# A change to a kernel

A Trainium2 kernel in raw Bass for eight cores. Each change is traced through the code before it is run; then its result is given, and at the end why.

## The inputs

From the reference program:

~~~python
kernel_name = 'mk_conv_preact_d2_conv_nhwc192_r2_f5de6b'
~~~

The reference program's inputs, by name, type and shape, before any split over the cores:

~~~text
x: float32 [16, 32, 32, 96]
L0_conv_Wq: float32 [96, 8, 32]
L0_conv_bq: float32 [8, 32]
L0_conv_Wk: float32 [98, 8, 32]
L0_conv_bk: float32 [8, 32]
L0_conv_Wv: float32 [98, 8, 32]
L0_conv_bv: float32 [8, 32]
L0_conv_Wo: float32 [8, 32, 96]
L0_conv_bo: float32 [96]
L1_conv_A: float32 [96, 96]
L1_conv_Bv: float32 [96]
L1_conv_Cv: float32 [96]
L1_conv_Dv: float32 [96]
L1_conv_res_scale: float32 [1]
~~~

## The kernel

This version passes the check below. Parts that the changes do not touch are left out, as marked.

~~~python
import concourse.bass as bass
from concourse import mybir
from contextlib import ExitStack
def after(eng, semaphore, count):
    if count > 0:
        eng.wait_ge(semaphore, count)
def scan_pieces(chunks, length, groups, ends_first):
    pieces, place, last = [], {}, length - 1
    def piece(name, powers, c0, c1, j, shift, src_j, *needs):
        place[name] = len(pieces)
        pieces.append((powers, c0, c1, j, shift, src_j, max([place[n] + 1 for n in needs], default=0)))
    def inside(c):
        return f"inside{next(n for n, (c0, c1) in enumerate(groups) if c0 <= c < c1)}.{last}"
    def end(c, powers):
        before = inside(0) if c == 1 else f"end{c - 1}"
# ... lines 16 to 33 left out
def conv_attention_scan(nc, ins, out, shape, heads, depth, groups):
    B, H, W, C = shape
    f32 = mybir.dt.float32
    ALU, ACT, AX = mybir.AluOpType, mybir.ActivationFunctionType, mybir.AxisListType
    P = 128
    N_TOK = H * W
    HP, WP = H + 2, W + 2
    BR, BC = 4, 8
    KR, KC = BR + 2, BC + 2
    NB, NQ, NK, KPAD = W // BC, BR * BC, KR * KC, 64
    STRIPS = H // BR
    SLOTS = B * STRIPS
    HG = heads // 2
    QC = NB * NQ
    CA = C + 3
    NSEQ = H + W + 2
    CHUNK = 4
# ... lines 51 to 53 left out
    NJ = N_TOK // P
    K_ROWS = [[(0, 6), (6, 8), (14, 10), (24, 10)], [(0, 10), (10, 12), (22, 12)]]
    VALUE_BUFS = 3
    V_ROWS, V_PAIRS = [(0, 12), (12, 24), (24, HP)], NB // 2
    V_KEYS = KC * max(r1 - r0 for r0, r1 in V_ROWS)
    WIN_SLOTS = [-1, 0, 3, 7, 8, 10]
    V_SLOTS = [0, 1, 1, 2, 4, 5, 7, 8, 9, 10, 11, 12]
# ... lines 61 to 64 left out
    y_v = out.rearrange("b h w c -> b (h w c)").rearrange("b (p n) -> b p n", p=P)
    PLACES = ("early", "mid", "late", "end")
    JOBS = {(-1, n): job for n, job in enumerate([("XT", 0, 0), ("XT", 0, 1), ("G1", 0), ("K", 0, 0, 0), ("K", 0, 0, 1)])}
    JOBS |= {(0, "early"): ("K", 0, 1, 0), (0, "mid"): ("K", 0, 1, 1), (1, "mid"): ("K", 0, 2, 0), (2, "early"): ("K", 0, 2, 1),
             (2, "end"): ("XT", 1, 0), (3, "early"): ("XT", 1, 1), (3, "late"): ("K", 0, 3, 0), (4, "early"): ("K", 0, 3, 1),
             (5, "mid"): ("G1", 1), (7, "early"): ("K", 1, 0, 0), (7, "mid"): ("K", 1, 0, 1),
# ... lines 71 to 95 stand in the diff
        wo = sb("wo", [P, 2, C])
        rows_in = sb("rows_in", [2, heads * depth + W + H])
        wv_rows, pos = rows_in[:, 0:heads * depth], rows_in[:, heads * depth:]
        wv_pos = sb("wv_pos", [P, 2, 2])
        drift = sb("drift", [2, C])
        lines = sb("lines", [C, W + H])
# ... lines 102 to 105 left out
        POWER = {1: A1, 2: A2, 3: A3, 4: A4}
        vecs = sb("vecs", [C, 5])
        bvec, cvec, dvec, res_vec, bovec = (vecs[:, n:n + 1] for n in range(5))
        drvec, minus_b = made_vecs[:, 0:1], made_vecs[:, 1:2]
        by_token = sb("by_token", [P, 2, NJ * C])
# ... lines 111 to 117 stand in the diff
        q_sb = sb("q_sb", [P, 2, 2, QC])
        DS = depth + 1
        v_tok = sb("v_tok", [P, 2, NB, 2, HG, DS])
        v_sb = sb("v_sb", [P, VALUE_BUFS, NB, 2, HG, DS])
        mx = sb("mx", [P, 2, heads])
        rsum = sb("rsum", [P, 2, heads])
        probs = sb("probs", [P, 2, heads, KPAD])
        pt_sb = sb("pt_sb", [P, 2, HG, NB, NQ])
# ... lines 126 to 128 left out
        STATS2 = 4
        stats2 = sb("stats2", [C, 2, STATS2, 6])
        gn2 = sb("gn2", [C, 2, 4])
# ... lines 132 to 138 left out
        gain = sb("gain", [C, 2, 2])
        direct = sb("direct", [C, 2, 2, H])
        weighed_lines = sb("weighed_lines", [C, 2, H])
# ... lines 142 to 151 stand in the diff
        def count(s, g):
            return s + 1 + (g or 0)
        def heads_of(g):
# ... lines 155 to 172 stand in the diff
        turned, ot_ready = sem("turned"), sem("ot_ready")
        projected, x1_ready, q_done, q_ready = (sem(n) for n in ("projected", "x1_ready", "q_done", "q_ready"))
        v_done, v_ready = sem("v_done"), sem("v_ready")
        win_ready = sem("win_ready")
        v_loaded = [sem(f"v_loaded{n}") for n in range(VALUE_BUFS)]
        xp_ready, res_ready, scale2 = (sem(n) for n in ("xp_ready", "res_ready", "scale2"))
        stats1_done, guarded1, rstd1 = (sem(n) for n in ("stats1_done", "guarded1", "rstd1"))
        stats2_done, averaged2, guarded2, rstd2 = (sem(n) for n in ("stats2_done", "averaged2", "guarded2", "rstd2"))
        members_made = sem("members_made")
        g2_done = sem("g2_done")
# ... lines 183 to 195 left out
        y_ready = [sem("y_ready0"), sem("y_ready1")]
        y_pool = sem("y_pool")
        out_done = [sem("out_done0"), sem("out_done1")]
# ... lines 199 to 213 stand in the diff
        def key_part(i, part, keys):
            r0, n = K_ROWS[i][part]
            return keys.rearrange("p (r w) -> p r w", w=WP)[:, r0:r0 + n, :]
        def key_bank(i, part, bank):
            n = K_ROWS[i][part][1]
            return bank[:, 0:n * WP].rearrange("p (r w) -> p r w", w=WP)
        def value_parts(s):
            i, n = divmod(s, STRIPS)
            parts = [(len(V_ROWS) * i + g, max(r0, BR * n), min(r1, BR * n + KR)) for g, (r0, r1) in enumerate(V_ROWS)]
            return [p for p in parts if p[1] < p[2]]
        def loads_of(s):
            return 16 * sum(2 * len(value_parts(n)) for n in range(s % VALUE_BUFS, s + 1, VALUE_BUFS))
        def groups_at(slot):
# ... lines 227 to 238 stand in the diff
            return state[:, i].rearrange("c a j n -> c (a j) n")[:, t0:t1, W:W + H]
        def diagonal(i, k):
            return state[:, i].rearrange("c a j n -> c (a j) n")[:, :, W + H + k]
        POOL_CHUNKS = [[(0, 4), (4, 8)], [(0, 2), (2, 4), (4, 6)]]
        DVE_CHUNKS = (6, 8)
        POOL_ROWS = H // 2
# ... lines 245 to 278 left out
        def _(sp):
            sp.dma_start(ident, ins["constants"][:, 0:P]).then_inc(norm_in, 16)
            half = slice(NJ // 2 * C, NJ * C)
            sp.dma_start(by_token[:, 0, half], x_v[0][:, half]).then_inc(x_halves[1], 16)
            sp.dma_start(weights[:, :, :].rearrange("c k n -> c (k n)"), ins["weights"]).then_inc(weights_in, 16)
            sp.dma_start(xp[C:CA, 0, :], ins["pos_k"]).then_inc(pos_in[0], 16)
            sp.dma_start(rows_in[:, :], ins["rows"]).then_inc(drift_in, 16)
            sp.dma_start(wo[:, :, :].rearrange("p g c -> p (g c)"), ins["wo"]).then_inc(drift_in, 16)
            sp.dma_start(fixed_in[:, P:], ins["constants"][:, P:]).then_inc(mask_in, 16)
            sp.dma_start(vecs[:, :], ins["vectors"]).then_inc(scan_in, 16)
            sp.dma_start(powers[:, A1, :], ins["A"]).then_inc(scan_in, 16)
            sp.dma_start(by_token[:, 1, :], x_v[1]).then_inc(x_loaded, 16)
            sp.dma_start(xp[C:CA, 1, :], ins["pos_k"]).then_inc(pos_in[1], 16)
            def load_values(s):
                after(sp, pv_done, s - VALUE_BUFS + 1)
                for g, r0, r1 in value_parts(s):
                    sp.wait_ge(v_ready, V_PAIRS * (g + 1))
                    n, first = divmod(s, STRIPS)[1], V_ROWS[g % len(V_ROWS)][0]
                    dst, src = KC * (r0 - BR * n), KC * (r0 - first)
                    for e in range(2):
                        sp.dma_start(v_sb[KPAD * e + dst:KPAD * e + dst + KC * (r1 - r0), s % VALUE_BUFS, :, e].rearrange("k b j d -> k b (j d)"),
                                     v_tok[src:src + KC * (r1 - r0), g % 2, :, e].rearrange("k b j d -> k b (j d)")).then_inc(v_loaded[s % VALUE_BUFS], 16)
            sp.wait_ge(values_zeroed, 1)
            sp.wait_ge(ones_made, 1)
            for s in range(SLOTS):
                load_values(s)
            for i in range(2):
                for u in range(2):
                    sp.wait_ge(out_copied[i], u + 1)
                    half = slice(NJ // 2 * C * u, NJ // 2 * C * (u + 1))
                    sp.dma_start(y_v[i][:, half], by_token[:, i, half]).then_inc(stored, 16)
            sp.wait_ge(stored, 16 * 4)
        @block.tensor
        def _(pe):
            def scores(s):
# ... lines 314 to 345 stand in the diff
                i, part = divmod(g, len(V_ROWS))
                r0, r1 = V_ROWS[part]
                after(pe, v_ready, m)
                pe.wait_ge(win_ready, g + 1)
                for t in range(2):
                    dst = v_ps[0:KC * (r1 - r0), heads * depth * t:heads * depth * (t + 1)].rearrange("k (e j d) -> k e j d", e=2, d=depth)
                    done = nc.tensor.matmul(dst, xw[:, g % 2, 2 * pair + t, 0:KC * (r1 - r0)], wv.rearrange("c (j e d) -> c e j d", e=2, d=depth),
                                            start=True, stop=True)
                done.then_inc(v_done, 1)
            def transposes(s, g=None):
# ... lines 356 to 362 stand in the diff
                done.then_inc(transposed, 1)
            def weighted(s, g=None):
                pe.wait_ge(v_loaded[s % VALUE_BUFS], loads_of(s))
# ... lines 366 to 371 stand in the diff
                    for b in range(NB):
                        done = nc.tensor.matmul(o_bank(g)[NQ * b:NQ * b + NQ, 2 * DS * j:2 * DS * (j + 1)],
                                                pt_sb[:, s % 2, j, b, :], v_sb[:, s % VALUE_BUFS, b, :, j, :], start=True, stop=True)
                done.then_inc(pv_done, 1)
            def turn(s, g=None):
# ... lines 377 to 389 stand in the diff
                        pe.wait_ge(ot_ready, s + 1 + half)
                    done = nc.tensor.matmul(proj_bank(s), wo[:, half, :], ot_sb[:, s % 2, half, :],
                                            start=(half == 0), stop=(half == 1))
                done.then_inc(projected, 1)
            def group_statistics(bank, stats):
                stats = stats[:, :, :].rearrange("c k n -> c (k n)")
                n = stats.shape[1]
                for m in range(MEMBERS):
                    done = nc.tensor.matmul(bank[0:C, n * m:n * m + n], members[:, m, :], stats, start=True, stop=True)
                return done
            def run_job(job):
                bank = BANK_OF.get(job, job_ps)
                if job[0] == "XT":
                    i, u = job[1:]
                    for j in range(NJ // 2):
                        jj = u * (NJ // 2) + j
# ... lines 406 to 412 stand in the diff
            def job_slot(s, where):
                job = JOBS.get((s, where))
# ... lines 415 to 427 stand in the diff
                    pe.wait_ge(stats1_done, 2 * (i + 1))
                elif job[0] == "G2":
                    pe.wait_ge(stats2_done, STATS2 * (i + 1))
                elif job[0] == "K":
                    pe.wait_ge(xp_ready, 2 * i + 2)
                run_job(job)
            def power_round(r):
                if r:
                    pe.wait_ge(power_made, r)
                else:
                    pe.wait_ge(scan_in, SCAN_IN)
                for n, (_, left, right) in enumerate(ROUNDS[r]):
                    dst = scan_ps[0:C, C * n:C * n + C]
                    if left is None:
                        done = nc.tensor.transpose(dst, powers[:, right, :], ident[0:C, 0:C])
# ... lines 443 to 445 left out
            def scan_product(i, p):
# ... lines 447 to 458 left out
                for j, power in enumerate(terms):
                    done = nc.tensor.matmul(scan_bank(i, p)[:, :, j, :], powers[:, POWER[power], :], state[:, i, c0 - shift:c1 - shift, src_j, :],
                                            start=True, stop=True)
                done.then_inc(scan_mm[i], 1)
            def out_transposes(i, u):
                pe.wait_ge(y_ready[i], u + 1)
                after(pe, y_pool, i * u)
                for j in range(NJ // 2):
                    done = nc.tensor.transpose(OUT_BANKS[i][u][:, C * j:C * j + C], y_cm[:, i, u * (NJ // 2) + j, :], ident[0:C, 0:C])
                done.then_inc(out_done[i], 1)
            def keep_busy(n, bank):
                for _ in range(n):
                    nc.tensor.matmul(bank[:, 0:P], blank[:, :], blank[:, :], start=True, stop=True)
            pe.wait_ge(blank_zeroed, 1)
            keep_busy(7, pt_ps)
            pe.wait_ge(norm_in, 16)
            for u in range(2):
# ... lines 476 to 488 stand in the diff
            for g in range(2):
                done = nc.tensor.matmul(scan_ps[0:2, 0:C], wv_pos[:, g, :], wo[:, g, :], start=(g == 0), stop=(g == 1))
            done.then_inc(drift_done, 1)
            keep_busy(1, pt_ps)
            pe.wait_ge(weights_in, 16)
            pe.wait_ge(pos_in[0], 16)
            pe.wait_ge(borders_zeroed, 1)
            pe.wait_ge(xp_ready, 1)
            run_job(("K", 0, 0, 0))
# ... lines 498 to 504 stand in the diff
                scores(s)
                for k in pieces_at(s, 1):
# ... lines 507 to 513 left out
                for k in pieces_at(s, 2):
                    scan_product(0, k)
# ... lines 516 to 521 stand in the diff
                for m in pairs_at(s)[-1:]:
                    values(m)
                if 1 <= s < LAST:
                    transposes(s - 1)
                for k in pieces_at(s, 3):
                    scan_product(0, k)
# ... lines 528 to 535 stand in the diff
                    turn(s - 2)
                job_slot(s, "end")
                if POWER_SLOT <= s < POWER_SLOT + len(ROUNDS):
                    power_round(s - POWER_SLOT)
            weighted(LAST - 1)
# ... lines 541 to 546 left out
            turn(LAST, 0)
            scan_product(0, next(rest))
            turn(LAST, 1)
            project(LAST - 1)
# ... lines 551 to 559 stand in the diff
            for u in range(2):
                out_transposes(0, u)
            keep_busy(6, scan_ps)
# ... lines 563 to 565 left out
        def _(act):
            def windows(g):
                i, part = divmod(g, len(V_ROWS))
                r0, r1 = V_ROWS[part]
# ... lines 570 to 572 left out
                src = bass.AP(tensor=first.tensor, offset=first.offset, ap=[first.ap[0], [BC, NB], [WP, r1 - r0], [1, KC]])
                nc.scalar.activation(xw[:, g % 2, :, 0:KC * (r1 - r0)].rearrange("p b (r w) -> p b r w", w=KC), src, ACT.Copy).then_inc(win_ready, 1)
            def exps(s, g=None):
                act.wait_ge(shifted, count(s, g))
                pr = probs[:, s % 2, heads_of(g), 0:NK]
                nc.scalar.activation(pr, pr, ACT.Exp, scale=SCALE).then_inc(exped, 1)
# ... lines 579 to 585 stand in the diff
                readers = [s for s in range(SLOTS) if g - 2 in [part[0] for part in value_parts(s)]]
                for s in readers[-VALUE_BUFS:]:
                    act.wait_ge(v_loaded[s % VALUE_BUFS], loads_of(s))
                act.wait_ge(v_done, m + 1)
                nc.scalar.activation(v_tok[0:n, g % 2, 2 * pair:2 * pair + 2].rearrange("k b e j d -> k (b e j) d")[:, :, 0:depth],
                                     v_ps[0:n, :].rearrange("k (h d) -> k h d", d=depth), ACT.Copy)\
                    .then_inc(v_ready, 1)
            def pt_copy(s, g=None):
                after(act, pv_done, s - 1)
                act.wait_ge(transposed, count(s, g))
# ... lines 596 to 598 left out
            def ot_copy(s, g=None):
                after(act, projected, s - 1)
                act.wait_ge(turned, count(s, g))
                h0, h1 = (0, 2) if g is None else (g, g + 1)
                nc.scalar.activation(ot_sb[:, s % 2, h0:h1].rearrange("p g q -> p (g q)"), ot_bank(g)[:, QC * h0:QC * h1], ACT.Copy).then_inc(ot_ready, 1)
            def drain_job(job):
                bank = BANK_OF.get(job, job_ps)
                act.wait_ge(job_done, done_at(job))
                if job[0] == "XT":
# ... lines 608 to 630 stand in the diff
                tokens = x1[:, i, :].rearrange("c (h w) -> c w h", w=W)
                nc.scalar.activation(rows(i, t0, t1), tokens[:, t0:t1], ACT.Identity, bias=b_bv[:, i, :], scale=s_bv[:, i, :])\
                    .then_inc(in_act[i], 1)
            def own_part(i):
                act.wait_ge(gain_ready, i + 1)
                nc.scalar.activation(own[:, i, :], x1[:, i, :], ACT.Identity, bias=gain[:, i, 1:2], scale=gain[:, i, 0:1]).then_inc(own_ready[i], 1)
            def weigh_down(i, c0, c1):
                act.wait_ge(scan_add[i], pieces_through(PIECES[i], c1 - 1))
                after(act, down_pool[0], i * len(POOL_CHUNKS[0]))
                dst = weighed[:, 0, chunk_rows(c0, c1)].rearrange("c (h w) -> c h w", w=W)
                nc.scalar.activation(dst, down(i, c0, c1), ACT.Copy, scale=cvec).then_inc(down_weighed[i], 1)
            def weigh_along(i, c0, c1):
                act.wait_ge(scan_add[i], len(PIECES[i]) if c1 == CHUNKS else pieces_through(PIECES[i], c1 - 1))
                after(act, y_ready[0], 2 * i)
                dst = weighed[:, 1, :].rearrange("c (h w) -> c h w", w=W)[:, :, CHUNK * c0:CHUNK * c1]
                nc.scalar.activation(dst, along(i, c0, c1), ACT.Copy, scale=cvec).then_inc(along_weighed[i], 1)
            def out_copy(i, u):
                act.wait_ge(out_done[i], u + 1)
                n = NJ // 2 * C
# ... lines 650 to 682 stand in the diff
                if s >= 3:
                    ot_copy(s - 3)
                if s == SCAN_FROM:
                    scan_inputs(0, 0, HALF)
                    scan_inputs(0, HALF, H)
# ... lines 688 to 727 left out
                    out_copy(i, u)
        @block.vector
# ... lines 730 to 737 stand in the diff
                after(dve, shifted, s - 1)
                nc.vector.tensor_reduce(mx[:, s % 2, heads_of(g)], probs[:, s % 2, heads_of(g), 0:NK], AX.X, ALU.max).then_inc(maxed, 1)
            def normalize_heads(s, g=None):
                order = "p (h d) -> p h d"
                by_heads = o_bank(g)[:, 0:heads * DS].rearrange(order, d=DS)[:, heads_of(g)]
                dve.wait_ge(pv_done, count(s, g))
                nc.vector.reciprocal(rsum[:, s % 2, heads_of(g)].unsqueeze(2), by_heads[:, :, depth:DS]).then_inc(recipd, 1)
                after(dve, turned, s - 1)
                dve.wait_ge(recipd, count(s, g))
# ... lines 747 to 759 left out
            def moments2(i, k):
                n = N_TOK // STATS2
                dve.wait_ge(x1_ready, STRIPS * i + (k + 1) * STRIPS // STATS2)
                nc.vector.bn_stats(stats2[:, i, k, :], x1[:, i, n * k:n * k + n]).then_inc(stats2_done, 1)
            def group_moments(gn, bank, parts, averaged, made):
                nc.vector.bn_aggr(gn[:, 0:2], bank[0:C, 0:MEMBERS * parts * 6]).then_inc(averaged[0], 1)
                dve.wait_ge(*averaged)
                nc.vector.tensor_scalar(gn[:, 2:3], gn[:, 1:2], EPS, None, ALU.add).then_inc(made, 1)
            def normalize(i, part):
                r0, r1 = NORM_ROWS[part]
                dve.wait_ge(rstd1, i + 1)
                nc.vector.tensor_scalar(xp_img[i][0:C, 1 + r0:1 + r1, 1:W + 1], x_cm[:, W * r0:W * r1].rearrange("c (h w) -> c h w", w=W),
                                        gn1[:, 0:1], gn1[:, 3:4], ALU.subtract, ALU.mult).then_inc(xp_ready, 1)
            def drain_keys(job):
# ... lines 774 to 794 stand in the diff
                dve.wait_ge(rstd2, i + 1)
                nc.vector.scalar_tensor_tensor(b_bv[:, i, :], gn[:, 3:4], minus_b, mean2[:, i, :], ALU.mult, ALU.mult)
                nc.vector.tensor_tensor(s_bv[:, i, :], gn[:, 3:4], bvec, ALU.mult)
                nc.vector.tensor_tensor(s_dr[:, i, :], gn[:, 3:4], drvec, ALU.mult).then_inc(scale2, 1)
# ... lines 799 to 803 left out
            def scan_sum(i, p):
                dve.wait_ge(scan_mm[i], p + 1)
                terms, c0, c1, j = PIECES[i][p][:4]
                dst = state[:, i, c0:c1, j:j + len(terms), :]
# ... lines 808 to 822 left out
            def add_down(i, c0, c1):
                dve.wait_ge(scan_add[i], pieces_through(PIECES[i], c1 - 1))
                dve.wait_ge(own_ready[i], 1)
                part = own[:, i, chunk_rows(c0, c1)].rearrange("c (h w) -> c h w", w=W)
                nc.vector.scalar_tensor_tensor(part, down(i, c0, c1), cvec, part, ALU.mult, ALU.add).then_inc(down_dve, 1)
            def finish(u):
                dve.wait_ge(lines_added[1], 2)
                dve.wait_ge(along_weighed[1], len(ALONG_CHUNKS[1]) - 1 + u)
                part = slice(0, H if u == 0 else POOL_ROWS)
                nc.vector.tensor_tensor(y_half(1, u)[:, part], half_of(weighed[:, 1, :], u)[:, part], half_of(own[:, 1, :], u)[:, part], ALU.add)\
                    .then_inc(y_ready[1], 1)
            def power_copy(r):
                dve.wait_ge(power_done, r + 1)
                first, n = ROUNDS[r][0][0], len(ROUNDS[r])
# ... lines 837 to 858 stand in the diff
                for p in pieces_at(s, 0):
# ... lines 860 to 866 stand in the diff
                    dve.wait_ge(borders_zeroed, 2)
                    normalize(1, 0)
# ... lines 869 to 899 left out
                if s == 4:
                    nc.vector.tensor_tensor(drvec, dvec, res_vec, ALU.add)
                    nc.vector.tensor_scalar(minus_b, bvec, -1.0, None, ALU.mult).then_inc(dr_made, 1)
# ... lines 903 to 910 left out
            add_residual(LAST - 1)
            add_residual(LAST)
# ... lines 913 to 919 stand in the diff
                scan_inputs(1, CHUNK * c0, CHUNK * c1)
                if n == 0:
                    nc.vector.tensor_scalar(diagonal(1, 1), x1[:, 1, LINES[1]], mean2[:, 1, :], s_bv[:, 1, :], ALU.subtract, ALU.mult)\
# ... lines 923 to 935 left out
        def _(pool):
# ... lines 937 to 958 left out
            def add_lines(source):
                for k, line in enumerate(LINES):
                    nc.gpsimd.tensor_tensor(own[:, 0, line], own[:, 0, line], source[:, k, :], ALU.add).then_inc(lines_added[0], 1)
            def finish(u):
                pool.wait_ge(along_weighed[0], len(ALONG_CHUNKS[0]))
                pool.wait_ge(lines_added[0], 4)
# ... lines 965 to 978 stand in the diff
            nc.gpsimd.memset(xp[0:C, 1, :], 0.0).then_inc(borders_zeroed, 1)
            nc.gpsimd.memset(v_tok[:, :, :, :, :, depth:DS], 1.0).then_inc(ones_made, 1)
            nc.gpsimd.memset(v_sb[:, :, :, :, :, :], 0.0).then_inc(values_zeroed, 1)
            shift(0)
            pool.wait_ge(lines_made, 1)
            of_columns, of_rows = lines[:, 0:W].unsqueeze(1), lines[:, W:W + H].unsqueeze(2)
            nc.gpsimd.tensor_tensor(fixed[:, :].rearrange("c (h w) -> c h w", w=W), of_columns.broadcast_to([C, H, W]),
                                    of_rows.broadcast_to([C, H, W]), ALU.add).then_inc(fixed_made, 1)
            pool.wait_ge(fixed_made, 1)
            for s in range(1, SLOTS):
                for g in halves(s):
# ... lines 990 to 998 stand in the diff
                if s == 6:
                    residual(1)
                if s == LAST:
# ... lines 1002 to 1004 left out
                if s == NORM2_SLOT + 1:
                    pool.wait_ge(guarded2, 1)
# ... lines 1007 to 1036 left out
    mask = _np.full((br * bc, pad), -1e30)
    mask[:, :kr * kc] = _np.where(near.reshape(br * bc, kr * kc), 0, -1e30)
    rows, cols = _np.meshgrid(_np.arange(-1, h + 1) - (h - 1) / 2, _np.arange(-1, w + 1) - (w - 1) / 2, indexing="ij")
# ... lines 1040 to 1053 left out
    heads, depth = given["L0_conv_bq"].shape
# ... lines 1055 to 1059 left out
    wv, wo = given["L0_conv_Wv"].reshape(-1, hd), given["L0_conv_Wo"].reshape(2, hd // 2, c)
# ... lines 1061 to 1076 left out
~~~

## The check

Each version is built for the chip and then run in the instruction-level simulator with its race detector on. The run must end, and the outputs must be finite and agree with the reference within bounds. A version can fail by a data race, a semaphore race, a deadlock, NaN or inf, wrong values, a read of memory that it has not written, or a refusal by the build. The simulator fills memory that was never written with NaN and refuses most reads of bytes that still belong to an earlier tile.

## Change 1, to the kernel above

~~~diff
--- before.py
+++ after.py
@@ -71,25 +71,24 @@
              (8, "early"): ("K", 1, 1, 0), (8, "mid"): ("K", 1, 1, 1), (10, "early"): ("K", 1, 2, 0), (10, "mid"): ("K", 1, 2, 1),
              (11, "early"): ("G2", 0)}
     ORDER = sorted(JOBS, key=lambda at: (at[0], PLACES.index(at[1]) if at[0] >= 0 else at[1]))
-    def drains(job):
-        if job[:3] == ("K", 0, 0):
-            return 0
-        return 2 if job[0] == "K" else 1
+    def drained_by_act(job):
+        return job[0] == "XT" or (job[0] == "K" and job[3] == 0)
     def done_at(job):
         return [JOBS[at] for at in ORDER].index(job) + 1
-    def drained_at(job, this=1):
-        return sum(drains(JOBS[at]) for at in ORDER[:done_at(job) - 1 + this])
+    def drains_to(job):
+        return sum(drained_by_act(JOBS[at]) == drained_by_act(job) for at in ORDER[:done_at(job)])
     ctx = ExitStack()
     with ctx:
         def sb(name, dims, dt=f32):
             return ctx.enter_context(nc.sbuf_tensor(name, dims, dt))
-        def pb(name):
-            return ctx.enter_context(nc.psum_tensor(name, [P, 512], f32))
+        def pb(name, banks=1):
+            return ctx.enter_context(nc.psum_tensor(name, [P, 512 * banks], f32))
         def sem(name):
             return ctx.enter_context(nc.semaphore(name))
         fixed_in = sb("fixed_in", [P, P + KPAD])
         ident = fixed_in[:, 0:P]
         members = sb("members", [C, MEMBERS, C])
+        parity = sb("parity", [P, 2])
         mask = fixed_in[:, P:P + NK].unsqueeze(1).broadcast_to([P, heads, NK])
         weights = sb("weights", [CA, 3, heads * depth])
         wk, wq, wv = (weights[:, n, :] for n in range(3))
@@ -111,7 +110,7 @@
         x_cm = sb("x_cm", [C, N_TOK])
         xp = sb("xp", [CA, 2, HP * WP])
         x_res = sb("x_res", [C, 2, N_TOK])
-        k_bd = sb("k_bd", [P, 2, 2, HG, HP * WP])
+        k_bd = sb("k_bd", [P, 2, 2, 2, HP * WP])
         stats1 = sb("stats1", [C, 2, 6])
         gn1 = sb("gn1", [C, 4])
         xw = sb("xw", [CA, 2, NB, V_KEYS])
@@ -142,10 +141,11 @@
         own = sb("own", [C, 2, N_TOK])
         weighed = sb("weighed", [C, 2, N_TOK])
         y_cm = sb("y_cm", [C, 2, NJ, P])
-        score_ps, pt_ps, o_ps, ot_ps, scan_ps, qo_ps, v_ps, job_ps = (
-            pb(n) for n in ("score_ps", "pt_ps", "o_ps", "ot_ps", "scan_ps", "qo_ps", "v_ps", "job_ps"))
-        SCAN_BANKS = [[scan_ps], [v_ps, score_ps, ot_ps]]
-        OUT_BANKS = [[job_ps, pt_ps], [qo_ps, o_ps]]
+        score_ps = pb("score_ps", 2)
+        score_banks = [score_ps[:, 0:512], score_ps[:, 512:1024]]
+        pt_ps, op_ps, qt_ps, scan_ps, v_ps, job_ps = (pb(n) for n in ("pt_ps", "op_ps", "qt_ps", "scan_ps", "v_ps", "job_ps"))
+        SCAN_BANKS = [[scan_ps], [v_ps, score_banks[0], qt_ps, score_banks[1]]]
+        OUT_BANKS = [[job_ps, pt_ps], [qt_ps, op_ps]]
         LAST = SLOTS - 1
         def halves(s):
             return (0, 1) if s == LAST else (None,)
@@ -155,18 +155,22 @@
             return slice(0, heads) if g is None else slice(HG * g, HG * g + HG)
         def pairs_of(g):
             return range(HG) if g is None else range(HG // 2 * g, HG // 2 * (g + 1))
-        def score_bank(g):
-            return v_ps if g == 1 else score_ps
+        def scores_of(g):
+            banks = score_ps[:, :].rearrange("p (r h k) -> p r h k", r=2, k=KPAD)[:, :, 0:HG, 0:NK]
+            return banks if g is None else banks[:, g:g + 1]
+        def by_bank(ap, g):
+            n = 2 if g is None else 1
+            return ap.rearrange("p (r h) k -> p r h k", r=n)
         def pt_bank(g):
             return job_ps if g == 1 else pt_ps
         def o_bank(g):
-            return o_ps if g is None else score_bank(g)
+            return op_ps if g is None else score_banks[g]
         def ot_bank(g):
-            return ot_ps if g is None else pt_bank(g)
+            return qt_ps[:, 2 * QC:4 * QC] if g is None else pt_bank(g)
         def proj_bank(s):
-            return o_ps[0:C, 0:QC] if s == LAST else qo_ps[0:C, 2 * QC:3 * QC]
+            return v_ps[0:C, 0:QC] if s in (LAST - 2, LAST) else op_ps[0:C, 3 * QC:4 * QC]
         NORM_ROWS = [(0, 2 * BR + 1), (2 * BR + 1, H)]
-        BANK_OF = {("XT", 0, 1): score_ps, ("K", 0, 0, 1): pt_ps, ("K", 0, 1, 1): scan_ps} | {("K", 1, part, 1): scan_ps for part in range(len(K_ROWS[1]))}
+        BANK_OF = {("XT", 0, 1): score_banks[0], ("K", 0, 0, 1): pt_ps, ("K", 0, 1, 1): scan_ps} | {("K", 1, part, 1): scan_ps for part in range(len(K_ROWS[1]))}
         masked, scored, maxed, shifted, exped, recipd = (sem(n) for n in ("masked", "scored", "maxed", "shifted", "exped", "recipd"))
         ones_made = sem("ones_made")
         transposed, pt_ready, pv_done, o_ready = (sem(n) for n in ("transposed", "pt_ready", "pv_done", "o_ready"))
@@ -199,15 +203,14 @@
         out_copied = [sem("out_copied0"), sem("out_copied1")]
         stored = sem("stored")
         power_done, power_made = sem("power_done"), sem("power_made")
-        first_keys = [sem("first_keys0"), sem("first_keys1")]
-        job_done, job_drained = sem("job_done"), sem("job_drained")
+        job_done, act_drained, dve_drained = sem("job_done"), sem("act_drained"), sem("dve_drained")
+        parity_made = sem("parity_made")
         x_halves, x_loaded = [sem("x_halves0"), sem("x_halves1")], sem("x_loaded")
         norm_in, mask_in, weights_in, drift_in, scan_in = (sem(n) for n in ("norm_in", "mask_in", "weights_in", "drift_in", "scan_in"))
         pos_in = [sem("pos_in0"), sem("pos_in1")]
         values_zeroed, pads_zeroed, borders_zeroed = (sem(n) for n in ("values_zeroed", "pads_zeroed", "borders_zeroed"))
         blank_zeroed = sem("blank_zeroed")
         DRIFT_IN, SCAN_IN = 32, 32
-        keys_zeroed = [sem("keys_zeroed0"), sem("keys_zeroed1")]
         drift_done, drift_made, lines_made, fixed_made = (sem(n) for n in ("drift_done", "drift_made", "lines_made", "fixed_made"))
         dr_made = sem("dr_made")
         xp_img = [xp[:, i, :].rearrange("p (h w) -> p h w", w=WP) for i in range(2)]
@@ -227,12 +230,12 @@
             return [g for g in range(len(WIN_SLOTS)) if WIN_SLOTS[g] == slot]
         def pairs_at(slot):
             return [m for m in range(len(V_SLOTS)) if V_SLOTS[m] == slot]
-        def act_heads(job):
-            if job == ("K", 0, 1, 1):
-                return HG - 1
-            return HG // 2 if job[1] == 0 else HG - 1 - job[3]
+        def drained(job):
+            return act_drained if drained_by_act(job) else dve_drained
         def by_head(scores):
             return scores.rearrange("p (h k) -> p h k", k=KPAD)
+        def columns_of(weight, hg):
+            return weight.rearrange("c (r g n) -> c g r n", r=2, g=2)[:, hg]
         def columns(i, t0, t1):
             return state[:, i].rearrange("c a j n -> c (a j) n")[:, t0:t1, 0:W]
         def rows(i, t0, t1):
@@ -314,32 +317,26 @@
                 i, n = divmod(s, STRIPS)
                 pe.wait_ge(q_ready, s + 1)
                 after(pe, masked, s)
-                if s == LAST:
-                    pe.wait_ge(v_ready, len(V_SLOTS))
                 needed = next(p for p, (r0, rows_) in enumerate(K_ROWS[i]) if BR * n + KR <= r0 + rows_)
-                pe.wait_ge(job_drained, drained_at(("K", i, needed, 1)))
                 for hg in range(2):
-                    if s == 0:
-                        pe.wait_ge(first_keys[hg], 2)
-                    for b in range(NB):
-                        keys = k_bd[:, i, hg].rearrange("p h (r w) -> p h r w", w=WP)
-                        keys = keys[:, :, BR * n:BR * n + KR, BC * b:BC * b + KC]
-                        bank = score_bank(hg) if s == LAST else score_ps
-                        dst = bank[NQ * b:NQ * b + NQ, 256 * hg:256 * hg + 256]
-                        dst = by_head(dst)[:, :, 0:NK].rearrange("p h (r w) -> p h r w", w=KC)
-                        done = nc.tensor.matmul(dst, q_sb[:, s % 2, hg, NQ * b:NQ * b + NQ], keys, start=True, stop=True)
-                    if hg in halves(s):
-                        done.then_inc(scored, 1)
-                if s != LAST:
-                    done.then_inc(scored, 1)
+                    pe.wait_ge(drained(("K", i, needed, hg)), drains_to(("K", i, needed, hg)))
+                    for r in range(2):
+                        part = slice(2 * depth * r, 2 * depth * (r + 1))
+                        for b in range(NB):
+                            keys = k_bd[part, i, hg].rearrange("p h (r w) -> p h r w", w=WP)
+                            keys = keys[:, :, BR * n:BR * n + KR, BC * b:BC * b + KC]
+                            dst = score_banks[r][NQ * b:NQ * b + NQ, 2 * KPAD * hg:2 * KPAD * (hg + 1)]
+                            dst = by_head(dst)[:, :, 0:NK].rearrange("p h (r w) -> p h r w", w=KC)
+                            done = nc.tensor.matmul(dst, q_sb[part, s % 2, hg, NQ * b:NQ * b + NQ], keys, start=True, stop=True)
+                done.then_inc(scored, 1)
             def queries(s):
                 i, n = divmod(s, STRIPS)
-                after(pe, x1_ready, s - 4)
+                after(pe, ot_ready, s - 3)
                 pe.wait_ge(xp_ready, 2 * i + (1 if n < 2 else 2))
                 src = xp_img[i][:, 1 + BR * n:1 + BR * n + BR, 1:W + 1].rearrange("p r (b c) -> p b r c", c=BC)
                 for hg in range(2):
-                    dst = qo_ps[:, QC * hg:QC * hg + QC].rearrange("p (b r c) -> p b r c", b=NB, c=BC)
-                    done = nc.tensor.matmul(dst, wq[:, P * hg:P * hg + P], src, start=True, stop=True)
+                    dst = qt_ps[:, QC * hg:QC * hg + QC].rearrange("p (b r c) -> p b r c", b=NB, c=BC)
+                    done = nc.tensor.matmul(dst, columns_of(wq, hg), src, start=True, stop=True)
                 done.then_inc(q_done, 1)
             def values(m):
                 g, pair = divmod(m, V_PAIRS)
@@ -356,7 +353,7 @@
                 pe.wait_ge(exped, count(s, g))
                 after(pe, pt_ready, s)
                 if g == 1:
-                    pe.wait_ge(job_drained, drained_at(JOBS[ORDER[-1]]))
+                    pe.wait_ge(drained(JOBS[ORDER[-1]]), drains_to(JOBS[ORDER[-1]]))
                 for j in pairs_of(g):
                     src = probs[:, s % 2, 2 * j:2 * j + 2, :].rearrange("p h k -> p (h k)")
                     done = nc.tensor.transpose(pt_bank(g)[:, P * j:P * j + P], src, ident)
@@ -366,6 +363,7 @@
                 pe.wait_ge(pt_ready, count(s, g))
                 if g is None:
                     after(pe, o_ready, s)
+                    after(pe, x1_ready, min(s, LAST - 2) - 1)
                 else:
                     pe.wait_ge(masked, count(s, g))
                 for j in pairs_of(g):
@@ -377,13 +375,17 @@
                 pe.wait_ge(o_ready, count(s, g))
                 if g is None:
                     after(pe, ot_ready, s)
+                    pe.wait_ge(q_ready, min(s + 4, SLOTS))
                 for half in range(2) if g is None else [g]:
                     done = nc.tensor.transpose(ot_bank(g)[:, QC * half:QC * half + QC], o_sb[:, s % 2, P * half:P * half + P], ident)
                 done.then_inc(turned, 1)
             def project(s):
-                pe.wait_ge(q_ready, min(s + 5, SLOTS))
-                after(pe, x1_ready, s if s != LAST else 0)
-                if s == LAST:
+                after(pe, x1_ready, s if s != LAST else LAST - 1)
+                if s < LAST - 2:
+                    pe.wait_ge(o_ready, s + 2)
+                if s == LAST - 2:
+                    pe.wait_ge(v_ready, len(V_SLOTS))
+                if s == LAST - 1:
                     pe.wait_ge(o_ready, LAST)
                 for half in range(2):
                     if half in halves(s) or half == 0:
@@ -406,7 +408,7 @@
                         done = nc.tensor.transpose(bank[0:C, P * j:P * j + P], by_token[:, i, C * jj:C * jj + C], ident)
                 elif job[0] == "K":
                     _, i, part, hg = job
-                    done = nc.tensor.matmul(key_bank(i, part, bank), wk[:, P * hg:P * hg + P], key_part(i, part, xp[:, i, :]), start=True, stop=True)
+                    done = nc.tensor.matmul(key_bank(i, part, bank), columns_of(wk, hg), key_part(i, part, xp[:, i, :]), start=True, stop=True)
                 else:
                     done = group_statistics(bank, stats1 if job[0] == "G1" else stats2[:, job[1]])
                 done.then_inc(job_done, 1)
@@ -415,13 +417,12 @@
                 if job is None:
                     return
                 i = job[1]
-                if job[0] == "K" and i == 1 and job[3] == 1:
-                    pe.wait_ge(job_drained, drained_at(("K", 1, job[2], 0), 0))
+                bank = BANK_OF.get(job, job_ps)
+                before = [JOBS[at] for at in ORDER[:done_at(job) - 1] if BANK_OF.get(JOBS[at], job_ps) is bank]
+                if before:
+                    pe.wait_ge(drained(before[-1]), drains_to(before[-1]))
+                if i == 1 and bank is scan_ps:
                     pe.wait_ge(power_made, len(ROUNDS))
-                elif job[:2] != ("K", 0):
-                    pe.wait_ge(job_drained, drained_at(job, 0))
-                elif job[2] >= 2:
-                    pe.wait_ge(job_drained, drained_at(job, 0))
                 if job[0] == "XT":
                     pe.wait_ge(x_loaded, 16)
                 elif job[0] == "G1":
@@ -476,13 +477,13 @@
                 pe.wait_ge(x_halves[u], 16)
                 run_job(("XT", 0, u))
             keep_busy(2, pt_ps)
-            pe.wait_ge(job_drained, 1)
+            pe.wait_ge(act_drained, drains_to(("XT", 0, 0)))
             pe.wait_ge(members_made, 1)
             pe.wait_ge(stats1_done, 2)
             run_job(("G1", 0))
             pe.wait_ge(drift_in, DRIFT_IN)
             for g in range(2):
-                done = nc.tensor.transpose((o_ps, ot_ps)[g][:, 0:2], wv_rows[:, P * g:P * g + P], ident[0:2, 0:2])
+                done = nc.tensor.transpose((op_ps, qt_ps)[g][:, 0:2], wv_rows[:, P * g:P * g + P], ident[0:2, 0:2])
             done.then_inc(drift_done, 1)
             keep_busy(2, pt_ps)
             pe.wait_ge(drift_made, 1)
@@ -498,7 +499,7 @@
             queries(0)
             run_job(("K", 0, 0, 1))
             pe.wait_ge(drift_made, 2)
-            nc.tensor.matmul(ot_ps[0:C, 0:W + H], drift[:, :], pos[:, :], start=True, stop=True).then_inc(drift_done, 1)
+            nc.tensor.matmul(op_ps[0:C, 0:W + H], drift[:, :], pos[:, :], start=True, stop=True).then_inc(drift_done, 1)
             for s in range(SLOTS):
                 for k in pieces_at(s, 0):
                     scan_product(0, k)
@@ -516,6 +517,7 @@
                 if s + 1 < SLOTS:
                     queries(s + 1)
                 if s == 2:
+                    pe.wait_ge(lines_made, 1)
                     weighted(0)
                 job_slot(s, "early")
                 job_slot(s, "mid")
@@ -528,8 +530,6 @@
                 if s >= 3:
                     project(s - 3)
                 job_slot(s, "late")
-                if s == 2:
-                    pe.wait_ge(lines_made, 1)
                 if s == LAST:
                     transposes(s, 0)
                 if s >= 2:
@@ -551,9 +551,9 @@
             project(LAST)
             scan_product(0, next(rest))
             pe.wait_ge(stats2_done, 2 * STATS2)
-            group_statistics(ot_ps, stats2[:, 1]).then_inc(g2_done, 1)
+            group_statistics(op_ps, stats2[:, 1]).then_inc(g2_done, 1)
             scan_product(0, next(rest))
-            keep_busy(4, qo_ps)
+            keep_busy(4, job_ps)
             scan_product(0, next(rest))
             for p in range(len(PIECES[1])):
                 scan_product(1, p)
@@ -579,7 +579,7 @@
             def q_copy(s):
                 after(act, scored, s - 1)
                 act.wait_ge(q_done, s + 1)
-                nc.scalar.activation(q_sb[:, s % 2].rearrange("p g q -> p (g q)"), qo_ps[:, 0:2 * QC], ACT.Copy).then_inc(q_ready, 1)
+                nc.scalar.activation(q_sb[:, s % 2].rearrange("p g q -> p (g q)"), qt_ps[:, 0:2 * QC], ACT.Copy).then_inc(q_ready, 1)
             def v_copy(m):
                 g, pair = divmod(m, V_PAIRS)
                 n = KC * (V_ROWS[g % len(V_ROWS)][1] - V_ROWS[g % len(V_ROWS)][0])
@@ -608,23 +608,19 @@
                     u = job[2]
                     dst = x_cm[:, :].rearrange("c (p j) -> c p j", j=NJ)[:, :, u * (NJ // 2):(u + 1) * (NJ // 2)]
                     src = bank[0:C, :].rearrange("c (j p) -> c p j", p=P)
-                    nc.scalar.activation(dst, src, ACT.Copy).then_inc(job_drained, 1)
+                    nc.scalar.activation(dst, src, ACT.Copy).then_inc(act_drained, 1)
                 else:
                     _, i, part, hg = job
-                    drained = first_keys[hg] if job[:3] == ("K", 0, 0) else job_drained
-                    for h in range(act_heads(job)):
-                        rows_ = slice(depth * h, depth * h + depth)
-                        done = nc.scalar.activation(key_part(i, part, k_bd[rows_, i, hg, h, :]), key_bank(i, part, bank[rows_]), ACT.Copy)
-                    done.then_inc(drained, 1)
+                    for e in range(2):
+                        done = nc.scalar.activation(key_part(i, part, k_bd[:, i, hg, e, :]), key_bank(i, part, bank), ACT.Copy, scale=parity[:, e:e + 1])
+                    done.then_inc(act_drained, 1)
             def job_slot(s, where):
                 job = JOBS.get((s, where), ("none",))
-                if job[0] not in ("XT", "K"):
+                if job[0] not in ("XT", "K") or not drained_by_act(job):
                     return
                 if job == ("XT", 1, 0):
                     act.wait_ge(xp_ready, 2)
                     act.wait_ge(res_ready, 1)
-                if job == ("K", 1, 0, 0):
-                    act.wait_ge(keys_zeroed[1], 4)
                 drain_job(job)
             def scan_inputs(i, t0, t1):
                 act.wait_ge(scale2, i + 1)
@@ -650,33 +646,28 @@
                 nc.scalar.activation(by_token[:, i, u * n:u * n + n], OUT_BANKS[i][u][:, 0:n], ACT.Copy).then_inc(out_copied[i], 1)
             half = slice(0, NJ // 2 * C)
             act.dma_start(by_token[:, 0, half], x_v[0][:, half]).then_inc(x_halves[0], 16)
-            act.wait_ge(pads_zeroed, 2)
-            zero = probs[:, 0, 0, 0:1]
-            nc.scalar.activation(k_bd[:, 0, 1, 2:4].rearrange("p h n -> p (h n)"), zero.broadcast_to([P, 2 * HP * WP]), ACT.Copy)\
-                .then_inc(keys_zeroed[0], 1)
             act.wait_ge(stats1_done, 1)
             drain_job(("XT", 0, 0))
             act.wait_ge(stats1_done, 2)
             drain_job(("XT", 0, 1))
             act.wait_ge(drift_done, 1)
             for g in range(2):
-                done = nc.scalar.activation(wv_pos[:, g, :], (o_ps, ot_ps)[g][:, 0:2], ACT.Copy)
+                done = nc.scalar.activation(wv_pos[:, g, :], (op_ps, qt_ps)[g][:, 0:2], ACT.Copy)
             done.then_inc(drift_made, 1)
             act.wait_ge(drift_done, 2)
             nc.scalar.activation(drift[:, :], scan_ps[0:2, 0:C], ACT.Copy, scale=-1.0).then_inc(drift_made, 1)
             act.wait_ge(pos_in[0], 16)
             act.wait_ge(borders_zeroed, 1)
-            act.wait_ge(keys_zeroed[0], 4)
+            act.wait_ge(parity_made, 1)
             drain_job(("K", 0, 0, 0))
             q_copy(0)
-            drain_job(("K", 0, 0, 1))
             windows(0)
             act.wait_ge(pos_in[1], 16)
             act.wait_ge(borders_zeroed, 2)
             act.wait_ge(scan_in, SCAN_IN)
             act.wait_ge(drift_done, 3)
-            nc.scalar.activation(lines[:, 0:W], ot_ps[0:C, 0:W], ACT.Identity, bias=bovec)
-            nc.scalar.activation(lines[:, W:W + H], ot_ps[0:C, W:W + H], ACT.Copy).then_inc(lines_made, 1)
+            nc.scalar.activation(lines[:, 0:W], op_ps[0:C, 0:W], ACT.Identity, bias=bovec)
+            nc.scalar.activation(lines[:, W:W + H], op_ps[0:C, W:W + H], ACT.Copy).then_inc(lines_made, 1)
             for s in range(SLOTS):
                 for g in groups_at(s):
                     windows(g)
@@ -730,8 +721,8 @@
         def _(dve):
             def add_mask(s, g=None):
                 after(dve, transposed, s - 1)
-                dve.wait_ge(scored, count(s, g))
-                nc.vector.tensor_tensor(probs[:, s % 2, heads_of(g), 0:NK], by_head(score_bank(g))[:, heads_of(g), 0:NK], mask[:, heads_of(g)], ALU.add)\
+                dve.wait_ge(scored, s + 1)
+                nc.vector.tensor_tensor(by_bank(probs[:, s % 2, heads_of(g), 0:NK], g), scores_of(g), by_bank(mask[:, heads_of(g)], g), ALU.add)\
                     .then_inc(masked, 1)
             def maxima(s, g=None):
                 dve.wait_ge(masked, count(s, g))
@@ -774,21 +765,18 @@
                 _, i, part, hg = job
                 bank = BANK_OF.get(job, job_ps)
                 dve.wait_ge(job_done, done_at(job))
-                drained = first_keys[hg] if job[:3] == ("K", 0, 0) else job_drained
-                for h in range(act_heads(job), HG):
-                    rows_ = slice(depth * h, depth * h + depth)
-                    done = nc.vector.tensor_copy(key_part(i, part, k_bd[rows_, i, hg, h, :]), key_bank(i, part, bank[rows_]))
-                done.then_inc(drained, 1)
+                r0, n = K_ROWS[i][part]
+                dst = k_bd[:, i, hg, :, WP * r0:WP * (r0 + n)]
+                nc.vector.tensor_tensor(dst, bank[:, 0:WP * n].unsqueeze(1).broadcast_to([P, 2, WP * n]),
+                                        parity[:, :].unsqueeze(2).broadcast_to([P, 2, WP * n]), ALU.mult).then_inc(dve_drained, 1)
             def job_slot(s, where):
                 job = JOBS.get((s, where), ("none",))
-                if job[0] == "K":
-                    if job == ("K", 1, 0, 0):
-                        dve.wait_ge(keys_zeroed[1], 4)
+                if job[0] == "K" and not drained_by_act(job):
                     drain_keys(job)
                 elif job[0] in ("G1", "G2"):
                     dve.wait_ge(job_done, done_at(job))
                     gn, parts, made = (gn1, 2, guarded1) if job[0] == "G1" else (gn2[:, job[1], :], STATS2, guarded2)
-                    group_moments(gn, job_ps, parts, (job_drained, drained_at(job)), made)
+                    group_moments(gn, job_ps, parts, (dve_drained, drains_to(job)), made)
             def scales(i):
                 gn = gn2[:, i, :]
                 dve.wait_ge(dr_made, 1)
@@ -837,22 +825,21 @@
                 assert [x[0] for x in ROUNDS[r]] == list(range(first, first + n))
                 nc.vector.tensor_copy(powers[:, first:first + n, :].rearrange("c k n -> c (k n)"), scan_ps[0:C, 0:C * n]).then_inc(power_made, 1)
             nc.vector.memset(blank[:, :], 0.0).then_inc(blank_zeroed, 1)
-            nc.vector.memset(k_bd[:, 0, 0, 0:3], 0.0).then_inc(keys_zeroed[0], 1)
             dve.wait_ge(norm_in, 16)
+            nc.vector.tensor_reduce(parity[:, :], ident.rearrange("p (a e d) -> p e a d", e=2, d=depth), AX.XY, ALU.add).then_inc(parity_made, 1)
             of_group = ident[0:C, 0:C].rearrange("p (g m) -> p m g", m=MEMBERS).unsqueeze(3)
             nc.vector.tensor_copy(members[:, :, :].rearrange("p m (g k) -> p m g k", k=MEMBERS),
                                   of_group.broadcast_to([C, MEMBERS, groups, MEMBERS])).then_inc(members_made, 1)
-            for u, bank in enumerate((job_ps, score_ps)):
+            for u, bank in enumerate((job_ps, score_banks[0])):
                 dve.wait_ge(job_done, u + 1)
                 nc.vector.bn_stats(stats1[:, u, :], bank[0:C, :]).then_inc(stats1_done, 1)
-            dve.wait_ge(job_drained, drained_at(("XT", 0, 1)))
+            dve.wait_ge(act_drained, drains_to(("XT", 0, 1)))
             dve.wait_ge(job_done, done_at(("G1", 0)))
-            group_moments(gn1, job_ps, 2, (job_drained, drained_at(("G1", 0))), guarded1)
+            group_moments(gn1, job_ps, 2, (dve_drained, drains_to(("G1", 0))), guarded1)
             dve.wait_ge(borders_zeroed, 1)
             normalize(0, 0)
             normalize(0, 1)
-            dve.wait_ge(keys_zeroed[0], 4)
-            drain_keys(("K", 0, 0, 0))
+            dve.wait_ge(parity_made, 1)
             drain_keys(("K", 0, 0, 1))
             dve.wait_ge(mask_in, 16)
             for s in range(SLOTS):
@@ -860,7 +847,7 @@
                     scan_sum(0, p)
                 if s in (4, 5):
                     u = s - 4
-                    dve.wait_ge(job_drained, drained_at(("XT", 1, u)))
+                    dve.wait_ge(act_drained, drains_to(("XT", 1, u)))
                     nc.vector.bn_stats(stats1[:, u, :], x_cm[:, :].rearrange("c (p j) -> c p j", j=NJ)[:, :, NJ // 2 * u:NJ // 2 * (u + 1)])\
                         .then_inc(stats1_done, 1)
                 if s == 6:
@@ -913,7 +900,7 @@
             moments2(1, 3)
             scan_sum(0, next(rest))
             dve.wait_ge(g2_done, 1)
-            group_moments(gn2[:, 1, :], ot_ps, STATS2, (averaged2, 1), guarded2)
+            group_moments(gn2[:, 1, :], op_ps, STATS2, (averaged2, 1), guarded2)
             scan_sum(0, next(rest))
             scales(1)
             for n, (c0, c1) in enumerate(SCAN_GROUPS):
@@ -965,14 +952,11 @@
                 nc.gpsimd.tensor_tensor(y_half(0, u), half_of(weighed[:, 1, :], u), half_of(own[:, 0, :], u), ALU.add).then_inc(y_ready[0], 1)
             def residual(i):
                 if i == 1:
-                    pool.wait_ge(job_drained, drained_at(("XT", 1, 1)))
+                    pool.wait_ge(act_drained, drains_to(("XT", 1, 1)))
                 nc.gpsimd.tensor_tensor(x_res[:, i, :], x_cm[:, :], fixed[:, :], ALU.add).then_inc(res_ready, 1)
             nc.gpsimd.memset(minus_half[:, :], -0.5).then_inc(pads_zeroed, 1)
             nc.gpsimd.memset(probs[:, :, :, :], 0.0).then_inc(pads_zeroed, 1)
-            nc.gpsimd.memset(k_bd[:, 0, 1, 0:2], 0.0).then_inc(keys_zeroed[0], 1)
             nc.gpsimd.memset(xp[0:C, 0, :], 0.0).then_inc(borders_zeroed, 1)
-            nc.gpsimd.memset(k_bd[:, 0, 0, 3:4], 0.0).then_inc(keys_zeroed[0], 1)
-            KEYS1_ZEROED_AT = [2, 3, 4, 6]
             pool.wait_ge(pads_zeroed, PADS)
             pool.wait_ge(guarded1, 1)
             inverse_root(gn1, rstd1)
@@ -990,9 +974,6 @@
                     shift(s, g)
                 if s == 1:
                     residual(0)
-                if s in KEYS1_ZEROED_AT:
-                    n = KEYS1_ZEROED_AT.index(s)
-                    nc.gpsimd.memset(k_bd[:, 1, n // 2, 2 * (n % 2):2 * (n % 2) + 2], 0.0).then_inc(keys_zeroed[1], 1)
                 if s == 5:
                     pool.wait_ge(guarded1, 2)
                     inverse_root(gn1, rstd1)
~~~

### Trace

1. Hunks in order.
 - Drain bookkeeping becomes `drained_by_act`/`drains_to`; `parity` is added.
 - `k_bd` shrinks to two planes per group.
 - PSUM becomes `score_ps` (2 banks), `pt_ps`, `op_ps`, `qt_ps`, `scan_ps`, `v_ps`, `job_ps`; scan, out, o, ot and proj banks move.
 - `act_drained`, `dve_drained` and `parity_made` replace `job_drained`, `first_keys` and `keys_zeroed`.
 - `scores`, `queries`, `weighted`, `turn`, `project` and `job_slot` get new waits.
 - Drift moves to `op_ps`/`qt_ps`; `lines_made` is waited for earlier.
 - ACT and DVE drains are split by `hg`; `add_mask` reads two banks; the zeroing of `k_bd` goes.

2. Sizes. `P = 128` slices of `heads * depth` and the 33-wide `DS` fit heads 8, depth 32, HG 4. K_ROWS sums to 34, so H = 32. QC = 128 gives NB 4, SLOTS 16, LAST 15. Banks: 2+6 = 8, all of PSUM. SBUF shrinks.

3. Head mapping. `columns_of` maps partition 64r+32e+n of group hg to head 4r+2hg+e. `scores` writes bank r, columns 128hg+64e, which is head slot 2hg+e. `scores_of(None)` reads (r, h) as 4r+h. Both orders agree.

4. Parity. `ident.rearrange("p (a e d) -> p e a d")` summed over a, d gives 1 where (p//32)%2 == e. Both drains write both planes e in full, so a foreign head's rows become value times 0. Does removing the memsets leave NaN? Rows 0..34 are covered by K_ROWS for each image and hg, and the bank columns read, WP*n ≤ 408, are those the matmul wrote. No unwritten byte remains.

5. Operands. `add_mask` has free dims [2, 4, 60], three dims each, with one PSUM input. The advanced notes of the Trainium skill allow one instruction to read several PSUM banks. The DVE drain has one PSUM input and one SBUF input. Copy with an AP scale already appears as `scale=cvec`. Row tiles at partitions 0 and 64 write banks r = 0 and r = 1, so two row tiles never share a bank here; the PSUM page makes that a collision otherwise.

6. Drain counts. ACT: XT00 1, XT01 2, K000 3, K010 4, K020 5, XT10 6, XT11 7, K030 8, K100 9, K110 10, K120 11. DVE: G1 1, K001 2, K011 3, K021 4, K031 5, G1' 6, K101 7, K111 8, K121 9, G2 10. Each semaphore has one incrementing engine, in ORDER. First: scores(0) waits 3 and 2. Middle: G1' on `job_ps` waits for K031, DVE 5. Last: G2 waits for K120, ACT 11. `transposes(15, 1)` waits DVE 10 before it reuses `job_ps`. These hold.

7. Scan bank after K121. The DVE reads `scan_ps` for K121 before its own G2 aggregation, whose wait for 10 precedes guarded2, rstd2, `scale2` and the scan inputs. That chain orders the later scan products.

8. Pads. ACT no longer waits `pads_zeroed`. The DVE writes `probs` only after `rstd1`, and Pool makes that after `pool.wait_ge(pads_zeroed, PADS)`. Closed.

9. Drift. The two transposes use `op_ps` and `qt_ps`; `drift_made` 1 precedes queries(0). The lines matmul goes to `op_ps`, which ACT reads before `lines_made`, and weighted(0) at slot 2 waits for it. ACT makes it before its slot loop, so there is no cycle.

10. `qt_ps` holds queries in columns 0:256 and turns in 256:512. queries(s) runs in slot s-1, after turn(s-4); its wait ot_ready ≥ s-3 is exactly that copy. ACT's `ot_copy(s - 3)` stands at the slot's start, so slot 3's queries(4), waiting 1, is met by ot_copy(0). turn(p) in slot p+2 waits q_ready ≥ p+4, the copy of queries(p+3). The last, turn(13), waits min(17,16) = 16. Sound.

11. `op_ps` holds weighted output in columns 0:264 and the projection in 384:512, one bank. For p < 13, project(p) waits o_ready ≥ p+2, so the DVE has finished reading weighted(p+1). project(13) and project(15) use `v_ps`; project(12) is still in `op_ps`. Does each weighted(s) wait for the DVE's read of the preceding projection? x1_ready after project(p) is read is p+1.
 - weighted(2): project(0) is the preceding projection, needs 1, waits min(2,13)-1 = 1.
 - weighted(13), slot 15: project(11) in slot 14, needs 12, waits 12.
 - weighted(14), after the loop: project(12) was issued in slot 15, so it needs 13. It waits min(14,13)-1 = 12.

12. Is the missing count supplied elsewhere? project(12) itself waits x1_ready ≥ 12 and o_ready ≥ 14. After it PE waits, in transposes(15,0), exped 16 and pt_ready 15; in turn(13), o_ready 14, ot_ready 13 and q_ready 16; in weighted(14), v_loaded 224, pt_ready 15 and o_ready 14. o_ready 14 was already met before project(12), so it says nothing about add_residual(12). exped 16 comes from masked, maxed and shifted of slot 15, which need scores(15) and not project(12). It would cover the read only if the DVE put that residual ahead of the slot-15 maxima; the DVE's slot order is left out. No printed wait names x1_ready 13 before weighted(14).

13. Consequence. weighted(14) has the PE write partitions 0..127 of `op_ps` while the DVE may read the projection at 384:512 in partitions 0:C of that bank. The bytes differ, but the PSUM page says any two engines in one bank and quadrant collide, whatever the columns.

14. Remaining places. project(15) in `v_ps` waits x1_ready 14, which is project(13)'s read. project(14) waits x1_ready 14 and o_ready 15. Final statistics in `op_ps` wait for stats2_done 8, behind x1_ready 16. At LAST, o_bank(g) is score_banks[g], guarded by masked 16 and 17. OUT_BANKS[1][0] is `qt_ps`, now also a scan bank; DVE's finish shares the queue of the scan sums, and their mutual order is partly left out.

15. Weighing. Layout, counts and most bank waits hold. The exposed place is weighted(14), whose cap makes its x1_ready wait one short of project(12). Unless the unseen DVE order covers it, the expected first failure is an unordered PE write and DVE read in the `op_ps` bank.

Verdict before the run: it fails with a data race (chance of passing: 42 in 100).

### Result

The version was refused by the build.

~~~text
AssertionError: matmul: the stationary operand (lhsT) lowers to [[768, 99], [128, 2], [1, 64]], which must be a [K, M] pattern with exactly one free dimension (got 3 dims including the partition dim); slice or rearrange lhsT so its free dims merge (the compiler back end: "RHS AP can only have one free dimension")
  line 1055, in kernel: conv_attention_scan(nc, args, out, (per, h, w, c), heads, depth, GROUPS)
  line 314, in conv_attention_scan: @block.tensor
  line 498, in _: run_job(("K", 0, 0, 0))
  line 411, in run_job: done = nc.tensor.matmul(key_bank(i, part, bank), columns_of(wk, hg), key_part(i, part, xp[:, i, :]), start=True, stop=True)
~~~

## Trying a fix

The message names PE's `run_job(("K", 0, 0, 0))`: the stationary operand lowers to 99 partitions at step 768, then free dims [128, 2] and [1, 64]. They come from the added `columns_of`, which splits 256 columns as (r g n) and picks one g: two 64-column runs, 128 apart. A gap of 64 columns keeps them from merging, and `matmul` allows `lhsT` one free dimension. `queries` passes `columns_of(wq, hg)` and has the same slip. The repair here makes each group's 128 columns contiguous while partition 64r+32e still carries head 4r+2hg+e, which step 3 relies on. Returning to plain slices alone would give head 4hg+2r+e and mix up the heads. Reordering `wk` and `wq` in the load keeps the score banks and head order; `wv` stays natural. The load becomes five DMAs, so PE must wait for 80 on `weights_in`.

~~~diff
--- before.py
+++ after.py
@@ -236,5 +236,5 @@
             return scores.rearrange("p (h k) -> p h k", k=KPAD)
         def columns_of(weight, hg):
-            return weight.rearrange("c (r g n) -> c g r n", r=2, g=2)[:, hg]
+            return weight[:, P * hg:P * hg + P]
         def columns(i, t0, t1):
             return state[:, i].rearrange("c a j n -> c (a j) n")[:, t0:t1, 0:W]
@@ -284,5 +284,11 @@
             half = slice(NJ // 2 * C, NJ * C)
             sp.dma_start(by_token[:, 0, half], x_v[0][:, half]).then_inc(x_halves[1], 16)
-            sp.dma_start(weights[:, :, :].rearrange("c k n -> c (k n)"), ins["weights"]).then_inc(weights_in, 16)
+            HD = heads * depth
+            key_query = ins["weights"][:, 0:2 * HD].rearrange("c (k n) -> c k n", k=2)
+            for g in range(2):
+                for r in range(2):
+                    to, fro = P * g + 2 * depth * r, P * r + 2 * depth * g
+                    sp.dma_start(weights[:, 0:2, to:to + 2 * depth], key_query[:, :, fro:fro + 2 * depth]).then_inc(weights_in, 16)
+            sp.dma_start(wv, ins["weights"][:, 2 * HD:3 * HD]).then_inc(weights_in, 16)
             sp.dma_start(xp[C:CA, 0, :], ins["pos_k"]).then_inc(pos_in[0], 16)
             sp.dma_start(rows_in[:, :], ins["rows"]).then_inc(drift_in, 16)
@@ -492,5 +498,5 @@
             done.then_inc(drift_done, 1)
             keep_busy(1, pt_ps)
-            pe.wait_ge(weights_in, 16)
+            pe.wait_ge(weights_in, 16 * 5)
             pe.wait_ge(pos_in[0], 16)
             pe.wait_ge(borders_zeroed, 1)
~~~

Each `lhsT` from `wk` or `wq` is now one run of 128 columns, and the four block loads put source column 128r+64g+n at 128g+64r+n, so heads keep their slots. PE alone is seen reading `weights`, after all 80 counts. The new DMAs have at most three dims, as the value loads do. The refusal hid everything later: the `x1_ready` cap for weighted(14), doubted in steps 11 to 13, and build rules for the new operands remain the main risk. Chance of passing: 64 in 100.

The patched version failed with a data race.

~~~text
PsumBankConflict: PSUM bank conflict (core 0): DVE READ(op_ps) and the earlier PE WRITE(op_ps) both use PSUM bank 3, partitions 0-31, and nothing orders them: the earlier instruction is PE instruction #736 and engine DVE is only synchronized with PE instructions through #727. Two engines may not access one 2048-byte PSUM bank within the same 32-partition quadrant at the same time, reads included and whether or not their bytes overlap (here partitions 0-31 on PE and 0-95 on DVE): the bank is one single-ported RAM per partition and the hardware does not arbitrate. On trn2 the NEFF runs to completion and NRT reports TRAINIUM_NC_ERROR_TYPE_PSUM_COLLISION (NRT_EXEC_COMPLETED_WITH_ERR, code 1004), a colliding read can return corrupted data and a colliding Activation or DVE write is mostly dropped; measured for every pairing of a PE write, an Activation read or write and a DVE read or write in one block, clean across quadrants and across banks. Order the two with a semaphore wait, or put them on different banks. (neuron-cc's scheduler fences such pairs, in a pass concourse does not run; Til
~~~

### A second try, on top of the first

The first cause was right: its refusal is gone, and a race that it hid now shows, the one in steps 11 to 13. In `op_ps`, bank 3, the DVE's READ spans partitions 0-95, C rows of a projection. It is synchronized with PE through #727; the PE WRITE, #736, spans 0-31. Counting from project(12) as #727, `transposes(LAST, 0)` and `turn(13)` likely add four, so weighted(14)'s second `j` starts at b = 0 on #736. Its `after(pe, x1_ready, min(s, LAST - 2) - 1)` waits for 12, the read of project(11); project(12) needs 13. The added cap sets it off. Either that wait rises to 13, which could deadlock on an unprinted DVE order, or project(12) leaves the bank. `v_ps` is free once `v_ready` reaches 12, and project(13) there already waits for `x1_ready` 13. The cap then suffices.

~~~diff
--- before.py
+++ after.py
@@ -169,5 +169,5 @@
             return qt_ps[:, 2 * QC:4 * QC] if g is None else pt_bank(g)
         def proj_bank(s):
-            return v_ps[0:C, 0:QC] if s in (LAST - 2, LAST) else op_ps[0:C, 3 * QC:4 * QC]
+            return v_ps[0:C, 0:QC] if s in (LAST - 3, LAST - 2, LAST) else op_ps[0:C, 3 * QC:4 * QC]
         NORM_ROWS = [(0, 2 * BR + 1), (2 * BR + 1, H)]
         BANK_OF = {("XT", 0, 1): score_banks[0], ("K", 0, 0, 1): pt_ps, ("K", 0, 1, 1): scan_ps} | {("K", 1, part, 1): scan_ps for part in range(len(K_ROWS[1]))}
@@ -388,7 +388,7 @@
             def project(s):
                 after(pe, x1_ready, s if s != LAST else LAST - 1)
-                if s < LAST - 2:
+                if s < LAST - 3:
                     pe.wait_ge(o_ready, s + 2)
-                if s == LAST - 2:
+                if s == LAST - 3:
                     pe.wait_ge(v_ready, len(V_SLOTS))
                 if s == LAST - 1:
~~~

The last projection in `op_ps` before weighted(14) is now project(11), and `x1_ready` 12 covers its read. In `v_ps`, `v_ready` 12 covers the value copies, and projections 13 and 15 wait for 13 and 14. The kernel before the change needed `v_ready` 12 earlier, in scores(LAST), so a deadlock is unlikely. Risk remains in the unprinted residual lines, which must use `proj_bank`, and in the tail, where `v_ps`, `qt_ps` and the score banks serve the scan. Chance of passing: 72 in 100.

The patched version passed the check.

The run confirms both repairs together: the permuted load keeps the outputs right, and with project(12) in `v_ps` no race is reported. It was not run on a chip. The patch cures both faults. It gives up the single `weights` load and project(12)'s place in `op_ps`. That raising the wait to 13 could deadlock is a guess at left-out DVE lines, and the count from #727 to #736 rests partly on left-out PE lines.

## Why change 1 failed

The message supplies the first rule: a stationary operand may have one free dimension besides its partitions. Before the change, `wk[:, P * hg:P * hg + P]` and the same slice of `wq` kept it. The PSUM page of the Trainium skill supplies the second: two engines may not be in one bank and quadrant at once, whatever the columns. Before the change, the projections up to project(14) had `qo_ps` and the weighted output `o_ps`.

On a chip. The build refuses this version, so no program exists and nothing reaches a chip.

The trace in hindsight. Step 5, headed "Operands", checked `add_mask`, the DVE drain and the ACT scale, and never the new `lhsT`. Step 3 had used `columns_of` for the head mapping alone; its "Both orders agree" held for q and k only through a view that the build refuses. It was assumed that a stationary operand may be any strided view.

The forecast rested on steps 11 to 13, and the run after the first try bore them out. It also settled what step 12 had left open: the unseen DVE order does not cover the read of project(12). The forecast named a real fault, but not the first one to be met.

To carry over. When a change replaces a plain slice given to a matmul as its stationary operand with a rearranged view, write out the view's steps and counts and check that its free dims merge into one, before tracing any semaphore. When it puts two kinds of output into one PSUM bank, recount the last waits against each read that comes before.
